# A change to a kernel

A Trainium2 kernel in raw Bass. Each change is traced through the code before it is run; then its result is given, and at the end why.

## The inputs

From the reference program:

~~~python
kernel_name = 'mk_adj_preln_d4_adj_r2_d3ab20'
~~~

The reference program's inputs, by name, type and shape:

~~~text
x: float32 [16, 512, 128]
adj: float32 [16, 512, 512]
nodemask: float32 [16, 512]
L0_gnn_W: float32 [128, 4, 32]
L0_gnn_a_src: float32 [4, 32]
L0_gnn_a_dst: float32 [4, 32]
L0_gnn_bias: float32 [128]
L1_gnn_W: float32 [7, 144, 128]
L1_gnn_W_edges: float32 [7, 16]
L1_gnn_b: float32 [512, 128]
L2_gnn_W: float32 [128, 128]
L2_gnn_b: float32 [128]
L3_gnn_gamma: float32 [128]
L3_gnn_beta: float32 [128]
L3_gnn_W_self: float32 [128, 128]
L3_gnn_W_neigh: float32 [128, 128]
~~~

## The kernel

This version passes the check below. Parts that the changes do not touch are left out, as marked.

~~~python
from contextlib import ExitStack
import concourse.bass as bass
from concourse import mybir
fp32 = mybir.dt.float32
bf16 = mybir.dt.bfloat16
ALU = mybir.AluOpType
ACT = mybir.ActivationFunctionType
AX = mybir.AxisListType
GRAPHS, N, F = 16, 512, 128
P = 128
T = N // P
HEADS = 4
# ... lines 13 to 17 left out
PARTS = 3
LN_EPS, DEG_EPS = 1e-5, 1e-8
SLOPE, SHIFT, EDGE = 0.2, 64.0, 0.5
ACT_SET = "natural_log_exp_and_others"
class Graph:
    def __init__(self, off, it=None):
        self.off, self.it, self.par = off, it, off % 2
# ... lines 25 to 29 left out
    def all(self, per):
        return self.th(per, per)
# ... lines 32 to 34 left out
    def has(self, n):
        return self.it is not None or self.off >= n
    def before(self, n):
        return Graph(self.off - n, self.it)
def of_graph(piece):
    return lambda g: None if g is None else piece(g)
def graph_kernel(nc, x, adj, nodemask, w0, a_src, a_dst, bias0, w1, w_edges, b1, w2, b2,
                 gamma, beta, w_self, w_neigh, out):
    ctx = ExitStack()
    with ctx:
        def sb(name, shape, dt=fp32):
            return ctx.enter_context(nc.sbuf_tensor(name, shape, dt))
        def sem(name):
            return ctx.enter_context(nc.semaphore(name))
        ident = sb("ident", [P, P])
# ... lines 50 to 52 left out
        w0c = sb("w0c", [P, F + 2 * HEADS])
        a_bc = sb("a_bc", [P, 2, F])
        wa_tmp = sb("wa_tmp", [P, 2, F])
        bias0_bc = sb("bias0_bc", [P, F])
        b2_bc = sb("b2_bc", [P, F])
        gamma_bc = sb("gamma_bc", [P, F])
        beta_bc = sb("beta_bc", [P, F])
        b1_sb = sb("b1_sb", [P, T, F])
        w1_sb = sb("w1_sb", [P, RELS, F])
        w1_edge = sb("w1_edge", [REL, RELS, F])
        edge_t = sb("edge_t", [REL, RELS])
        c_row = sb("c_row", [1, RELS, F])
        c_left = sb("c_left", [1, RELS * F])
        c_parts = sb("c_parts", [1, PARTS, RELS * F], bf16)
        c_rows = sb("c_rows", [P, RELS * F], bf16)
        ident_b = sb("ident_b", [P, P], bf16)
# ... lines 69 to 76 stand in the diff
        adj_tr = [sb(f"adj_tr{i}", [P, T, N]) for i in range(2)]
        x_in = [sb(f"x_in{i}", [P, T, F]) for i in range(2)]
        x1 = [sb(f"x1_{i}", [P, T, F]) for i in range(2)]
        y_out = sb("y_out", [P, T, F])
        sums = [sb(f"sums{i}", [P, 2, T]) for i in range(2)]
        deg = [sb(f"deg{i}", [P, 3, T]) for i in range(2)]
        zero_deg = [sb(f"zero_deg{i}", [P, 2, T]) for i in range(2)]
        deg_pow = [sb(f"deg_pow{i}", [P, 3, T]) for i in range(2)]
        scales = [sb(f"scales{i}", [P, 4, T]) for i in range(2)]
        sum_left = sb("sum_left", [P, 2, T])
        sum_cols = [sb(f"sum_cols{i}", [P, T, P], bf16) for i in range(2)]
        junk = sb("junk", [P, T, N], bf16)
        xb = [sb(f"xb{i}", [P, T, F]) for i in range(2)]
        st0 = sb("st0", [P, T, 6])
        mv0 = sb("mv0", [P, T, 2])
        ve0 = sb("ve0", [P, T])
# ... lines 93 to 95 left out
        h0t = sb("h0t", [P, N])
        mask = sb("mask", [P, T, N], bf16)
        nmask = sb("nmask", [P, T, N], bf16)
# ... lines 99 to 109 left out
        parts = [sb(f"part{i}", [P, T, HEADS, VAL], bf16) for i in range(PARTS)]
        pos = [sb(f"pos{i}", [P, T, N], bf16) for i in range(2)]
# ... lines 112 to 116 left out
        att = sb("att", [P, T, F])
        xe = sb("xe", [P, T, F])
        xf = sb("xf", [P, T, F])
        stl = sb("stl", [P, T, 6])
        mvl = sb("mvl", [P, T, 2])
        vel = sb("vel", [P, T])
        rstdl = sb("rstdl", [P, T])
        gl = sb("gl", [P, T, F])
        h1 = sb("h1", [P, T, F])
        h1t = sb("h1t", [P, N])
        aht = sb("aht", [P, N])
        atht = sb("atht", [P, N])
        sum_rows = sb("sum_rows", [P, N], bf16)
        x1b = sb("x1b", [P, T, F])
        best = sb("best", [P, T, F])
# ... lines 132 to 140 stand in the diff
        ve4 = sb("ve4", [P, T])
# ... lines 142 to 150 stand in the diff
        lg = sb("lg", [P, T, F])
        sp = sb("sp", [P, T, F])
        early_t = [ctx.enter_context(nc.psum_tensor(f"early_t{i}", [P, N], fp32)) for i in range(2)]
        early_a = ctx.enter_context(nc.psum_tensor("early_a", [P, 2, 512], fp32))
        late_a = [ctx.enter_context(nc.psum_tensor(f"late_a{i}", [P, 2, 512], fp32)) for i in range(2)]
        bank = [late_a[0][:, 0, :], late_a[0][:, 1, :], late_a[1][:, 0, :], late_a[1][:, 1, :]]
        gate_dve = sem("gate_dve")
        s_const = sem("s_const")
        s_adj = [sem(f"s_adj{i}") for i in range(2)]
        s_x = [sem(f"s_x{i}") for i in range(2)]
        s_store = sem("s_store")
        s_pool = sem("s_pool")
# ... lines 163 to 168 stand in the diff
        edges = sem("edges")
        nedges = sem("nedges")
        deg_in = sem("deg_in")
        deg_out = sem("deg_out")
        deg_ok = sem("deg_ok")
        cols_ok = sem("cols_ok")
        xb_ok = sem("xb_ok")
        bn0 = sem("bn0")
        pow0 = sem("pow0")
        cen0 = sem("cen0")
        h0_ok = sem("h0_ok")
        h0t_ps = sem("h0t_ps")
        h0t_sb = sem("h0t_sb")
        proj_ps = sem("proj_ps")
        hv_ok = sem("hv_ok")
# ... lines 184 to 200 left out
        num_ok = sem("num_ok")
        mean_ps = sem("mean_ps")
        end0 = sem("end0")
        bnl = sem("bnl")
        powl = sem("powl")
        cenl = sem("cenl")
        hl = sem("hl")
        sums_ps = sem("sums_ps")
        sums_sb = sem("sums_sb")
        h1t_ps = sem("h1t_ps")
        h1t_sb = sem("h1t_sb")
        hw_ps = sem("hw_ps")
        best_ok = sem("best_ok")
        x1b_ok = sem("x1b_ok")
        x2_ok = sem("x2_ok")
# ... lines 216 to 237 stand in the diff
        y_ok = sem("y_ok")
        CONST_LOADS = 13 + RELS
        block = ctx.enter_context(nc.Block())
        def run_steps(eng, step):
            step(None, None, Graph(0))
            step(None, Graph(0), Graph(1))
            with eng.Fori(0, (GRAPHS - 2) // 2) as it:
                for u in range(2):
                    step(Graph(u, it), Graph(1 + u, it), Graph(2 + u, it))
            step(Graph(GRAPHS - 2), Graph(GRAPHS - 1), None)
            step(Graph(GRAPHS - 1), None, None)
        @block.sync
        def _(sync):
            def load(g):
                if g.has(2):
                    sync.wait_ge(h1t_ps, g.before(2).th(3, 3))
                sync.dma_start(adj_in[g.par][:, :, :], adj[bass.ts(g.number(), 1), :, :].rearrange(
                    "g (t p) m -> p (g t) m", p=P)).then_inc(s_adj[g.par], 16)
# ... lines 256 to 259 left out
                sync.dma_start(x_in[g.par][:, :, :], x[bass.ts(g.number(), 1), :, :].rearrange(
                    "g (t p) f -> p (g t) f", p=P)).then_inc(s_x[g.par], 16)
            def store(g):
                sync.wait_ge(y_ok, g.all(1))
# ... lines 264 to 275 left out
        def _(pool):
            nc.gpsimd.memset(ident[:], 0.0).then_inc(s_pool, 1)
            pool.wait_ge(s_pool, 1)
            nc.gpsimd.affine_select(out=ident[:], in_=ident[:], compare_op=ALU.not_equal, fill=1.0,
                                    base=0, pattern=[[-1, P]], channel_multiplier=1).then_inc(s_pool, 1)
            nc.gpsimd.memset(half_neg[:], -0.5).then_inc(s_pool, 1)
            pool.wait_ge(s_pool, 3)
            @of_graph
            def add_bias(g):
                pool.wait_ge(s_x[g.par], g.loaded())
                if g.has(2):
                    pool.wait_ge(end0, g.before(2).all(7))
                nc.gpsimd.tensor_tensor(xb[g.par][:], x_in[g.par][:], bias0_bc[:].unsqueeze(1).broadcast_to([P, T, F]),
                                        ALU.add).then_inc(xb_ok, 1)
# ... lines 290 to 294 left out
            def degrees(g):
                pool.wait_ge(deg_in, g.all(3))
                nc.gpsimd.tensor_tensor(deg_pow[g.par][:].rearrange("p a t -> p (a t)"),
                                        deg[g.par][:].rearrange("p a t -> p (a t)"),
                                        half_neg[:], ALU.pow).then_inc(deg_out, 1)
            @of_graph
            def values(g):
# ... lines 302 to 305 left out
                for k in range(2):
                    last = nc.gpsimd.tensor_tensor(
                        val[:, :, :, k * GRP:k * GRP + HF],
                        hv[:].rearrange("p t (h f) -> p t h f", h=HEADS),
                        val[:, :, :, k * GRP + HF:k * GRP + GRP].broadcast_to([P, T, HEADS, HF]), ALU.mult)
# ... lines 311 to 318 left out
            def add_b1(g):
# ... lines 320 to 322 left out
                nc.gpsimd.tensor_tensor(x1b[:], x1[g.par][:], b1_sb[:], ALU.add).then_inc(x1b_ok, 1)
# ... lines 324 to 330 left out
                degrees(n)
                rstd(3)(g)
                rstd(1)(n)
            run_steps(nc.gpsimd, step)
        @block.scalar
        def _(act):
            nc.scalar.preload_act_table_set(ACT_SET)
            small = [
                (w0c[:, 0:F], w0.rearrange("d h f -> d (h f)")),
                (a_bc[:, 0, :], a_src.rearrange("h f -> (h f)").partition_broadcast(P)),
                (a_bc[:, 1, :], a_dst.rearrange("h f -> (h f)").partition_broadcast(P)),
                (bias0_bc[:], bias0.partition_broadcast(P)),
                (b2_bc[:], b2.partition_broadcast(P)),
                (gamma_bc[:], gamma.partition_broadcast(P)),
                (beta_bc[:], beta.partition_broadcast(P)),
# ... lines 346 to 352 stand in the diff
            for dst, src in small:
                act.dma_start(dst, src).then_inc(s_const, 16)
            for n, r in enumerate(ORDER):
                act.dma_start(w1_sb[:, n, :], w1[r, 0:F, :]).then_inc(s_const, 16)
            act.dma_start(edge_t[:], w_edges.rearrange("r d -> d r"), allow_slow_non_contiguous=True).then_inc(s_rows, 16)
            act.wait_ge(s_setup, 8)
            for row in range(2 * PARTS + 1):
                lo, hi = ((2, 4), (0, 2), (4, 7))[row // PARTS]
                act.dma_start(c_rows[row * PARTS:(row + 1) * PARTS, lo * F:hi * F],
                              c_parts[0:1, :, lo * F:hi * F]).then_inc(s_rows, 16)
            def scaled(dst, src, scale, func=ACT.Copy):
                for t in range(T):
                    last = nc.scalar.activation(dst[:, t, :], src[:, t, :], func, scale=scale[:, t:t + 1])
                return last
            @of_graph
            def adjacency(g):
                for t in range(T):
                    act.wait_ge(adj_ps, g.th(t + 1, T))
                    if t == 0:
                        if g.has(2):
                            act.wait_ge(g3_ps, g.before(2).all(1))
# ... lines 374 to 377 left out
                    nc.scalar.activation(adj_tr[g.par][:, t, :], early_t[t % 2][:], ACT.Copy,
                                         accum_out=sums[g.par][:, 0, t:t + 1]).then_inc(adj_sb, 1)
            @of_graph
            def row_sums(g):
                act.wait_ge(s_adj[g.par], g.loaded())
                if g.has(1):
                    act.wait_ge(row_sum, g.before(1).all(1))
                for t in range(T):
                    last = nc.scalar.activation(junk[:, t, :], adj_in[g.par][:, t, :], ACT.Copy,
                                                accum_out=sums[g.par][:, 1, t:t + 1])
                last.then_inc(row_sum, 1)
            @of_graph
            def hidden0(g):
# ... lines 391 to 394 left out
                scaled(h0, g0, rstd0).then_inc(h0_ok, 1)
            @of_graph
            def h0_transposed(g):
# ... lines 398 to 400 left out
                nc.scalar.copy(h0t[:], early_t[0][:]).then_inc(h0t_sb, 1)
            @of_graph
            def projected(g):
# ... lines 404 to 408 left out
                nc.scalar.copy(hv[:].rearrange("p (a b) f -> p a b f", a=2),
# ... lines 410 to 418 left out
            def weights(g):
# ... lines 420 to 423 left out
                nc.scalar.activation(val[:, :, :, GRP + HF], s_rel[:], ACT.Exp, bias=shift_c[:, 0:1],
                                     scale=SLOPE).then_inc(b_ok, 1)
# ... lines 426 to 430 left out
            def part_hi(g):
# ... lines 432 to 434 left out
                nc.scalar.copy(parts[0][:], val[:]).then_inc(hi_ok, 1)
            @of_graph
            def part_mid(g):
                act.wait_ge(rest_ok, g.all(1))
                nc.scalar.copy(parts[1][:], rest[:]).then_inc(mid_ok, 1)
            @of_graph
            def sums_across(g):
# ... lines 442 to 444 left out
                nc.scalar.copy(sum_rows[:], bank[3].bitcast(bf16)[:, 0:N]).then_inc(sums_sb, 1)
            @of_graph
            def hidden1(g):
# ... lines 448 to 451 left out
                scaled(h1, gl, rstdl).then_inc(hl, 1)
            def operand(k, dst):
                @of_graph
                def piece(g):
                    act.wait_ge(h1t_ps, g.th(k + 1, 3))
                    nc.scalar.copy(dst[:], bank[k]).then_inc(h1t_sb, 1)
                return piece
            @of_graph
            def hidden2(g):
                act.wait_ge(powl, g.th(2, 3))
                act.wait_ge(cenl, g.th(2, 3))
                if g.has(1):
                    act.wait_ge(h2t_ps, g.before(1).all(1))
                scaled(h2, gl, rstdl).then_inc(hl, 1)
            @of_graph
            def h2_transposed(g):
                act.wait_ge(h2t_ps, g.all(1))
# ... lines 469 to 506 stand in the diff
                nc.scalar.activation(mag[:], pre[:], ACT.Abs).then_inc(soft, 1)
                act.wait_ge(soft, g.th(1, 3))
                nc.scalar.activation(ex[:], mag[:], ACT.Exp, scale=-1.0).then_inc(soft, 1)
                act.wait_ge(soft, g.th(2, 3))
                nc.scalar.activation(lg[:], ex[:], ACT.Ln, bias=1.0).then_inc(soft, 1)
            act.wait_ge(s_setup, 4)
            def step(p, g, n):
                adjacency(n)
                sums_across(g)
                operand(0, h1t)(g)
                hidden0(n)
                h0_transposed(n)
                operand(1, aht)(g)
                projected(n)
                weights(n)
                operand(2, atht)(g)
                no_edges(n)
                part_hi(n)
                part_mid(n)
                softplus(p)
                row_sums(n)
# ... lines 528 to 540 stand in the diff
            V = nc.vector
            V.memset(c_rows[:], 0.0)
            V.memset(shift_c[:], SHIFT)
            V.memset(mean_w[:], 1.0 / N)
            for i in range(2):
                V.memset(sum_cols[i][:, :, 7 * PARTS:P], 0.0)
                last = V.memset(sum_cols[i][:, :, 6 * PARTS:7 * PARTS], 1.0)
            last.then_inc(s_setup, 1)
# ... lines 549 to 555 stand in the diff
            dve.wait_ge(s_setup_pe, 1)
            V.tensor_copy(w2_t[:], early_t[0][:, 0:P])
            V.tensor_copy(mask_t[:].rearrange("p g t -> p (g t)"), early_t[0][:, P:P + GRAPHS * T])
            V.tensor_copy(c_row[:].rearrange("p r f -> p (r f)"),
                          early_a[0:1, :, :].rearrange("p a n -> p (a n)")[:, 0:RELS * F]).then_inc(s_setup, 1)
            dve.wait_ge(s_setup, 3)
            c_flat = c_row[:].rearrange("p r f -> p (r f)")
            V.tensor_copy(c_parts[:, 0, :], c_flat).then_inc(s_setup, 1)
            dve.wait_ge(s_setup, 4)
            V.tensor_tensor(c_left[:], c_flat, c_parts[:, 0, :], ALU.subtract).then_inc(s_setup, 1)
            dve.wait_ge(s_setup, 5)
            V.tensor_copy(c_parts[:, 1, :], c_left[:]).then_inc(s_setup, 1)
            dve.wait_ge(s_setup, 6)
            V.tensor_tensor(c_parts[:, 2, :], c_left[:], c_parts[:, 1, :], ALU.subtract).then_inc(s_setup, 1)
            V.tensor_copy(ident_b[:], ident[:]).then_inc(s_setup, 1)
            def norm(src, g, stats, mv, ve, cen, relu, bn, per, k, cen_sig):
# ... lines 572 to 580 left out
                V.tensor_scalar(ve[:], mv[:, :, 1], LN_EPS, None, ALU.add).then_inc(bn, 1)
                for t in range(T):
                    if relu:
                        last = V.tensor_scalar(cen[:, t, :], src[:, t, :], mv[:, t, 0:1], 0.0,
                                               ALU.subtract, ALU.max)
                    else:
                        last = V.tensor_scalar(cen[:, t, :], src[:, t, :], mv[:, t, 0:1], None,
                                               ALU.subtract)
                last.then_inc(cen_sig, 1)
            @of_graph
            def norm0(g):
                dve.wait_ge(s_x[g.par], g.loaded())
                if g.has(1):
                    dve.wait_ge(h0_ok, g.before(1).all(1))
                norm(x_in[g.par], g, st0, mv0, ve0, g0, True, bn0, 3, 0, cen0)
            @of_graph
            def edge_mask(g):
                dve.wait_ge(adj_sb, g.all(T))
                if g.has(1):
                    dve.wait_ge(nedges, g.before(1).all(1))
                if g.has(1):
                    dve.wait_ge(pos_ok, g.before(1).all(HEADS))
                V.tensor_scalar(mask[:], adj_tr[g.par][:], EDGE, None, ALU.is_gt).then_inc(edges, 1)
            @of_graph
# ... lines 605 to 611 stand in the diff
                V.tensor_scalar(deg[g.par][:, 0, :], sums[g.par][:, 1, :], 1.0, DEG_EPS, ALU.add, ALU.add
                                ).then_inc(deg_in, 1)
                dve.wait_ge(deg_in, g.th(2, 3))
                V.tensor_tensor(deg[g.par][:, 1:3, :], sums[g.par][:], zero_deg[g.par][:], ALU.add
                                ).then_inc(deg_in, 1)
                cols = sum_cols[g.par][:, :, 0:6 * PARTS].rearrange("p t (a i j) -> p a t i j", a=2, i=PARTS)
                thrice = [P, 2, T, PARTS]
                if g.has(2):
                    dve.wait_ge(sums_ps, g.before(2).all(1))
                V.tensor_copy(cols[:, :, :, 0, :], sums[g.par][:].unsqueeze(3).broadcast_to(thrice)).then_inc(cols_ok, 1)
                dve.wait_ge(cols_ok, g.th(1, 4))
                V.tensor_tensor(sum_left[:], sums[g.par][:], cols[:, :, :, 0, 0], ALU.subtract).then_inc(cols_ok, 1)
                dve.wait_ge(cols_ok, g.th(2, 4))
                V.tensor_copy(cols[:, :, :, 1, :], sum_left[:].unsqueeze(3).broadcast_to(thrice)).then_inc(cols_ok, 1)
                dve.wait_ge(cols_ok, g.th(3, 4))
                V.tensor_tensor(cols[:, :, :, 2, :], sum_left[:].unsqueeze(3).broadcast_to(thrice), cols[:, :, :, 1, :],
                                ALU.subtract).then_inc(cols_ok, 1)
            @of_graph
            def scores(g):
# ... lines 631 to 643 left out
                V.tensor_scalar(neg_s[:], sd[:, :, 0, :], -1.0, None, ALU.mult).then_inc(negs_ok, 1)
            @of_graph
            def node_scales(g):
                dve.wait_ge(deg_out, g.all(1))
                sc, dp, zd = scales[g.par], deg_pow[g.par], zero_deg[g.par]
                V.tensor_tensor(sc[:, 0, :], zd[:, 0, :], dp[:, 1, :], ALU.subtract)
                V.tensor_tensor(sc[:, 1, :], dp[:, 2, :], zd[:, 1, :], ALU.subtract)
                V.tensor_tensor(sc[:, 2, :], dp[:, 0, :],
                                mask_t[:, bass.ts(g.number(), 1), :].rearrange("p g t -> p (g t)"), ALU.mult
# ... lines 653 to 658 left out
            def weights(g):
                dve.wait_ge(smax_ps, g.all(1))
                top = early_a[:, 1, 0:HEADS].unsqueeze(1).broadcast_to([P, T, HEADS])
                V.tensor_tensor(s_rel[:], sd[:, :, 0, :], top, ALU.subtract)
                V.tensor_tensor(d_top[:], sd[:, :, 1, :], top, ALU.add).then_inc(rel_ok, 1)
                dve.wait_ge(rel_ok, g.th(1, 2))
                V.tensor_scalar(d_low[:], d_top[:], SLOPE - 1.0, 0.0, ALU.mult, ALU.min).then_inc(rel_ok, 1)
            @of_graph
            def part_rest(g):
# ... lines 668 to 670 left out
                V.tensor_tensor(rest[:], val[:], parts[0][:], ALU.subtract).then_inc(rest_ok, 1)
            @of_graph
            def part_lo(g):
# ... lines 674 to 676 left out
                V.tensor_tensor(parts[2][:], rest[:], parts[1][:], ALU.subtract).then_inc(lo_ok, 1)
            def head(h):
                @of_graph
                def piece(g):
# ... lines 681 to 687 left out
                    for t in range(T):
                        last = V.scalar_tensor_tensor(pos[h % 2][:, t, :], early_t[(h + 1) % 2][:],
                                                      neg_s[:, t, h:h + 1], mask[:, t, :],
                                                      ALU.is_gt, ALU.mult)
                    last.then_inc(pos_ok, 1)
                return piece
            def pair(g, q):
# ... lines 695 to 703 left out
                for a in range(2):
                    last = V.tensor_tensor(low[:, 2 * a:2 * a + 2, :, :], acc[a][:, :, :, GRP:VAL],
                                           a2[:, 2 * a:2 * a + 2, hs].unsqueeze(3).broadcast_to([P, 2, 2, GRP]),
                                           ALU.mult)
                last.then_inc(low_ok, 1)
                dve.wait_ge(low_ok, g.th(q + 1, 2))
                for a in range(2):
                    last = V.tensor_tensor(num[:, 2 * a:2 * a + 2, hs, :], acc[a][:, :, :, 0:GRP],
                                           low[:, 2 * a:2 * a + 2, :, :], ALU.subtract)
                last.then_inc(num_ok, 1)
            @of_graph
            def attention(g):
# ... lines 716 to 719 left out
                V.tensor_tensor(den[:], num[:, :, :, HF], empty[:], ALU.add).then_inc(end0, 1)
                dve.wait_ge(mean_ps, g.all(1))
                V.tensor_tensor(xe[:].rearrange("p t (h f) -> p t h f", h=HEADS),
                                early_t[1][:, 0:F].rearrange("p (h f) -> p h f", h=HEADS).unsqueeze(1).broadcast_to(
                                    [P, T, HEADS, HF]),
                                empty[:].unsqueeze(3).broadcast_to([P, T, HEADS, HF]), ALU.mult).then_inc(end0, 1)
# ... lines 726 to 729 left out
                V.tensor_tensor(xf[:], xe[:], xb[g.par][:], ALU.add).then_inc(end0, 1)
                dve.wait_ge(end0, g.th(4, 7))
                V.tensor_tensor(att[:].rearrange("p t (h f) -> p t h f", h=HEADS), num[:, :, :, 0:HF],
                                rden[:].unsqueeze(3).broadcast_to([P, T, HEADS, HF]), ALU.mult).then_inc(end0, 1)
# ... lines 734 to 736 left out
                V.tensor_tensor(x1[g.par][:], att[:], xf[:], ALU.add).then_inc(end0, 1)
            @of_graph
            def norm1(g):
# ... lines 740 to 742 left out
                norm(x1[g.par], g, stl, mvl, vel, gl, True, bnl, 12, 0, cenl)
            def largest(t):
                @of_graph
                def piece(g):
                    dve.wait_ge(hw_ps, g.th(t + 1, T))
                    V.tensor_reduce(best[:, t, :], late_a[t % 2][:].rearrange("p a n -> p (a n)")[:, 0:RELS * F]
                                    .rearrange("p (r f) -> p f r", f=F), AX.X, ALU.max).then_inc(best_ok, 1)
                return piece
            @of_graph
            def residual1(g):
                dve.wait_ge(best_ok, g.all(T))
                dve.wait_ge(x1b_ok, g.all(1))
                V.tensor_tensor(x2[:], best[:], x1b[:], ALU.add).then_inc(x2_ok, 1)
            @of_graph
            def norm2(g):
                dve.wait_ge(x2_ok, g.all(1))
# ... lines 759 to 773 stand in the diff
                dve.wait_ge(x3_ok, g.all(1))
                dve.wait_ge(hl, g.th(2, 2))
                norm(x3, g, stl, mvl, vel, gl, True, bnl, 12, 2, cenl)
            @of_graph
            def norm4(g):
                dve.wait_ge(cenl, g.th(3, 3))
                for t in range(T):
                    last = V.bn_stats(stl[:, t, :], gl[:, t, :])
                last.then_inc(bnl, 1)
                dve.wait_ge(bnl, g.th(10, 12))
                dve.sem_inc(gate_dve, 1)
                for t in range(T):
                    last = V.bn_aggr(mv4[:, t, :], stl[:, t, :])
                last.then_inc(bnl, 1)
                dve.wait_ge(bnl, g.th(11, 12))
                V.scalar_tensor_tensor(ve4[:], vel[:], LN_EPS, mv4[:, :, 1], ALU.mult, ALU.add).then_inc(bnl, 1)
                for t in range(T):
                    last = V.scalar_tensor_tensor(xg[:, t, :], gl[:, t, :], mv4[:, t, 0:1], gamma_bc[:],
                                                  ALU.subtract, ALU.mult)
                last.then_inc(xg_ok, 1)
            @of_graph
            def affine(g):
# ... lines 796 to 802 stand in the diff
                                                  ALU.mult, ALU.add)
# ... lines 804 to 816 stand in the diff
                dve.wait_ge(pre_ok, g.all(1))
                V.scalar_tensor_tensor(sp[:], pre[:], 0.0, lg[:], ALU.max, ALU.add).then_inc(sp_ok, 1)
                dve.wait_ge(sp_ok, g.all(1))
                V.tensor_tensor(y_out[:], sp[:], x3[:], ALU.add).then_inc(y_ok, 1)
            def step(p, g, n):
                norm0(n)
                edge_mask(n)
                scores(n)
                head(0)(n)
                top_score(n)
                weights(n)
                head(1)(n)
                largest(0)(g)
                part_rest(n)
                largest(1)(g)
                part_lo(n)
                largest(2)(g)
                largest(3)(g)
                residual1(g)
                norm2(g)
# ... lines 837 to 843 stand in the diff
                residual2(g)
                norm3(g)
                norm4(g)
                affine(g)
                node_scales(n)
                attention(n)
                norm1(n)
                laplace(g)
            run_steps(nc.vector, step)
        @block.tensor
        def _(pe):
            mm, tr = nc.tensor.matmul, nc.tensor.transpose
            pe.wait_ge(s_pool, 2)
            pe.wait_ge(s_const, 16 * CONST_LOADS)
            pe.wait_ge(s_rows, 16)
            tr(early_t[0][:, 0:P], w2_in[:], ident[:])
            tr(early_t[0][:, P:P + GRAPHS * T], mask_in[:], ident[0:GRAPHS * T, 0:GRAPHS * T])
            for n, r in enumerate(ORDER):
                last = mm(early_a[0:1, n // 4, (n % 4) * F:(n % 4 + 1) * F], edge_t[:, r:r + 1], w1_edge[:, r, :],
# ... lines 863 to 866 left out
            def adjacency(g):
                pe.wait_ge(s_adj[g.par], g.loaded())
                for t in range(T):
# ... lines 870 to 877 left out
                    for i in range(T):
                        last = tr(early_t[t % 2][:, i * P:(i + 1) * P], adj_in[g.par][:, i, t * P:(t + 1) * P],
                                  ident[:])
                    last.then_inc(adj_ps, 1)
            @of_graph
            def h0_transposed(g):
                pe.wait_ge(adj_sb, g.th(3, T))
                pe.wait_ge(h0_ok, g.all(1))
                for t in range(T):
                    last = tr(early_t[0][:, t * P:(t + 1) * P], h0[:, t, :], ident[:])
                last.then_inc(h0t_ps, 1)
            @of_graph
            def project(g):
# ... lines 891 to 893 left out
                for t in range(T):
                    last = mm(early_a[:, t // 2, (t % 2) * 136:(t % 2 + 1) * 136], h0t[:, t * P:(t + 1) * P], w0c[:],
                              start=True, stop=True)
                last.then_inc(proj_ps, 1)
            def head(h):
                @of_graph
                def piece(g):
# ... lines 901 to 903 left out
                    if hh == 0:
# ... lines 905 to 910 left out
                        for i in range(T):
                            for t in range(T):
                                for n in range(PARTS):
                                    o = (i % 2) * 2 * VAL
                                    mm(early_a[:, i // 2, o:o + 2 * VAL].rearrange("p (h v) -> p h v", h=2)[:, :, GRP:VAL],
                                       nmask[:, t, i * P:(i + 1) * P], parts[n][:, t, 2 * q:2 * q + 2, GRP:VAL],
                                       start=(i % 2 == 0 and t == 0 and n == 0), stop=False, skip_group_check=True)
                    pe.wait_ge(pos_ok, g.th(h + 1, HEADS))
                    for i in range(T):
                        o = ((i % 2) * 2 + hh) * VAL
                        for t in range(T):
                            for n in range(PARTS):
                                last = mm(early_a[:, i // 2, o:o + VAL], pos[h % 2][:, t, i * P:(i + 1) * P],
                                          parts[n][:, t, h, :], start=False,
                                          stop=(i % 2 == 1 and hh == 1 and t == T - 1 and n == PARTS - 1),
                                          skip_group_check=True)
# ... lines 927 to 934 left out
            def top_rows(g):
                pe.wait_ge(smaxp_ok, g.all(1))
                pe.wait_ge(hv_ok, g.all(1))
                tr(early_a[0:HEADS, 0, 0:P], smax_p[:], ident[:]).then_inc(smaxp_ps, 1)
            @of_graph
            def top_all(g):
                pe.wait_ge(smaxt_ok, g.all(1))
                mm(early_a[:, 1, 0:HEADS], smax_t[:, 0:1].broadcast_to([HEADS, P]), ident[0:HEADS, 0:HEADS],
                   start=True, stop=True).then_inc(smax_ps, 1)
            def spread(g, h):
                if h == 0:
                    pe.wait_ge(adj_sb, g.all(T))
                elif h == 1:
                    pe.wait_ge(h0t_sb, g.all(1))
                else:
                    pe.wait_ge(pos_ok, g.th(h - 1, HEADS))
                for i in range(T):
                    last = tr(early_t[(h + 1) % 2][:, i * P:(i + 1) * P],
                              sd[:, i, 1, h:h + 1].broadcast_to([P, P]), ident[:])
                last.then_inc(dbc_ps, 1)
            @of_graph
            def finish(g):
                pe.wait_ge(pos_ok, g.th(3, HEADS))
                for t in range(T):
                    last = mm(early_t[1][:, 0:F], mean_w[:], hv[:, t, :], start=(t == 0), stop=(t == T - 1))
                last.then_inc(mean_ps, 1)
            @of_graph
# ... lines 962 to 968 stand in the diff
                pe.wait_ge(hl, g.th(1, 2))
                if g.has(1):
                    pe.wait_ge(xnt_sb, g.before(1).all(1))
                for t in range(T):
                    last = tr(bank[0][:, t * P:(t + 1) * P], h1[:, t, :], ident[:])
                last.then_inc(h1t_ps, 1)
                if g.has(1):
                    pe.wait_ge(pre_ok, g.before(1).all(1))
                pe.wait_ge(adj_sb, g.all(T))
                for t in range(T):
                    last = mm(bank[1], h1[:, t, :], adj_tr[g.par][:, t, :], start=(t == 0), stop=(t == T - 1))
                last.then_inc(h1t_ps, 1)
            @of_graph
            def norm1_tr(g):
                for t in range(T):
                    last = mm(bank[2], h1[:, t, :], adj_in[g.par][:, t, :], start=(t == 0), stop=(t == T - 1))
                last.then_inc(h1t_ps, 1)
            @of_graph
            def relations(g):
                pe.wait_ge(s_rows, 16 * 8)
                for t in range(T):
                    if t == 0:
                        pe.wait_ge(h1t_sb, g.th(3, 3))
                        pe.wait_ge(sums_sb, g.all(1))
                    elif t >= 2:
                        pe.wait_ge(best_ok, g.th(t - 1, T))
                    blk = slice(t * P, (t + 1) * P)
                    acc = late_a[t % 2]
                    mm(acc[:, 0, 0:2 * F], aht[:, blk], w1_sb[:, 0:2, :], start=True, stop=False, skip_group_check=True)
                    mm(acc[:, 0, 2 * F:4 * F], atht[:, blk], w1_sb[:, 2:4, :], start=False, stop=False, skip_group_check=True)
                    mm(acc[:, 0, :], sum_rows[:, blk], c_rows[:, 0:4 * F], start=False, stop=True, skip_group_check=True)
                    mm(acc[:, 1, 0:3 * F], h1t[:, blk], w1_sb[:, 4:7, :], start=True, stop=False)
                    mm(acc[:, 1, 0:3 * F], sum_rows[:, blk], c_rows[:, 4 * F:7 * F], start=False, stop=True
                       ).then_inc(hw_ps, 1)
            @of_graph
            def conv(g):
                pe.wait_ge(hl, g.th(2, 2))
                pe.wait_ge(best_ok, g.all(T))
# ... lines 1007 to 1053 stand in the diff
                h0_transposed(n)
                project(n)
                spread01(n)
                top_rows(n)
                norm1_tr(g)
                top_all(n)
                relations(g)
                head(0)(n)
# ... lines 1062 to 1068 stand in the diff
                norm3(g)
                laplace(g)
            run_steps(nc.tensor, step)
_INS = ["x", "adj", "nodemask", "L0_gnn_W", "L0_gnn_a_src", "L0_gnn_a_dst", "L0_gnn_bias", "L1_gnn_W",
        "L1_gnn_W_edges", "L1_gnn_b", "L2_gnn_W", "L2_gnn_b", "L3_gnn_gamma", "L3_gnn_beta",
        "L3_gnn_W_self", "L3_gnn_W_neigh"]
_OUT = ((GRAPHS, N, F), "float32")
def kernel(**inputs):
    import numpy as np
    import concourse.bacc as bacc
    from concourse.bass_utils import run_bass_kernel_spmd as run
    nc = bacc.Bacc("TRN2", target_bir_lowering=False, num_devices=1)
    arrays, args = {}, []
    for name in _INS:
        a = np.ascontiguousarray(inputs[name])
        arrays[f"in_{name}"] = a
# ... lines 1085 to 1089 left out
~~~

## The check

Each version is built for the chip and then run in the instruction-level simulator with its race detector on. The run must end, and the outputs must be finite and agree with the reference within bounds. A version can fail by a data race, a semaphore race, a deadlock, NaN or inf, wrong values, a read of memory that it has not written, or a refusal by the build. The simulator fills memory that was never written with NaN and refuses most reads of bytes that still belong to an earlier tile.

## Change 1, to the kernel above

~~~diff
--- before.py
+++ after.py
@@ -69,8 +69,11 @@
         w2_in = sb("w2_in", [P, F])
         w2_t = sb("w2_t", [P, F])
         w3_self = sb("w3_self", [P, F])
-        w3_neigh = sb("w3_neigh", [P, F])
-        w3_sum = sb("w3_sum", [P, F])
+        w3_both = sb("w3_both", [P, 2, F])
+        b2_left = sb("b2_left", [P, F])
+        b2_parts = sb("b2_parts", [P, PARTS, F], bf16)
+        b2_rows = sb("b2_rows", [P, F], bf16)
+        ones_b = sb("ones_b", [P, P], bf16)
         mask_in = sb("mask_in", [GRAPHS * T, P])
         mask_t = sb("mask_t", [P, GRAPHS, T])
         adj_in = [sb(f"adj_in{i}", [P, T, N]) for i in range(2)]
@@ -132,9 +135,7 @@
         x2 = sb("x2", [P, T, F])
         h2 = sb("h2", [P, T, F])
         h2t = sb("h2t", [P, N])
-        lin2 = sb("lin2", [P, T, F])
         y2 = sb("y2", [P, T, F])
-        ay2t = sb("ay2t", [P, N])
         r2 = sb("r2", [P, T, F])
         x3 = sb("x3", [P, T, F])
         mv4 = sb("mv4", [P, T, 2])
@@ -142,9 +143,8 @@
         xg = sb("xg", [P, T, F])
         xn = sb("xn", [P, T, F])
         xnt = sb("xnt", [P, N])
+        u3 = sb("u3", [P, T, F])
         z3 = sb("z3", [P, T, F])
-        g3t = sb("g3t", [P, N])
-        p2 = sb("p2", [P, T, F])
         pre = sb("pre", [P, T, F])
         mag = sb("mag", [P, T, F])
         ex = sb("ex", [P, T, F])
@@ -163,6 +163,7 @@
         s_setup = sem("s_setup")
         s_setup_pe = sem("s_setup_pe")
         s_rows = sem("s_rows")
+        s_b2 = sem("s_b2")
         adj_ps = sem("adj_ps")
         adj_sb = sem("adj_sb")
         row_sum = sem("row_sum")
@@ -216,22 +217,18 @@
         h2t_ps = sem("h2t_ps")
         h2t_sb = sem("h2t_sb")
         lin2_ps = sem("lin2_ps")
-        lin2_ok = sem("lin2_ok")
         y2_ok = sem("y2_ok")
         ay2_ps = sem("ay2_ps")
-        ay2_sb = sem("ay2_sb")
-        back_ps = sem("back_ps")
         r2_ok = sem("r2_ok")
         x3_ok = sem("x3_ok")
         xg_ok = sem("xg_ok")
         xn_ok = sem("xn_ok")
         xnt_ps = sem("xnt_ps")
         xnt_sb = sem("xnt_sb")
+        lap_ps = sem("lap_ps")
+        u3_ok = sem("u3_ok")
         z3_ok = sem("z3_ok")
         g3_ps = sem("g3_ps")
-        g3_sb = sem("g3_sb")
-        p3_ps = sem("p3_ps")
-        p2_ok = sem("p2_ok")
         pre_ok = sem("pre_ok")
         soft = sem("soft")
         sp_ok = sem("sp_ok")
@@ -346,7 +343,7 @@
                 (b1_sb[:], b1.rearrange("(t p) f -> p t f", p=P)),
                 (w2_in[:], w2),
                 (w3_self[:], w_self),
-                (w3_neigh[:], w_neigh),
+                (w3_both[:, 1, :], w_neigh),
                 (mask_in[:], nodemask.rearrange("g (t p) -> (g t) p", p=P)),
                 (w1_edge[:], w1[:, F:F + REL, :].rearrange("r d o -> d r o")),
             ]
@@ -469,38 +466,30 @@
                 nc.scalar.copy(h2t[:], bank[0]).then_inc(h2t_sb, 1)
             @of_graph
             def conv_in(g):
-                act.wait_ge(lin2_ok, g.all(1))
-                scaled(y2, lin2, deg_pow[g.par][:, 0, :]).then_inc(y2_ok, 1)
-            @of_graph
-            def conv_out(g):
+                act.wait_ge(lin2_ps, g.all(1))
+                scaled(y2, bank[1].rearrange("p (t f) -> p t f", t=T), deg_pow[g.par][:, 0, :]).then_inc(y2_ok, 1)
+            @of_graph
+            def conv_relu(g):
                 act.wait_ge(ay2_ps, g.all(1))
-                nc.scalar.copy(ay2t[:], bank[2]).then_inc(ay2_sb, 1)
-            @of_graph
-            def conv_relu(g):
-                act.wait_ge(back_ps, g.all(1))
                 if g.has(1):
                     act.wait_ge(x3_ok, g.before(1).all(1))
-                scaled(r2, bank[3].rearrange("p (t f) -> p t f", t=T), scales[g.par][:, 2, :],
+                scaled(r2, bank[2].rearrange("p (t f) -> p t f", t=T), scales[g.par][:, 2, :],
                        ACT.Relu).then_inc(r2_ok, 1)
-            @of_graph
-            def laplace_in(g):
-                act.wait_ge(xn_ok, g.all(1))
-                scaled(z3, xn, scales[g.par][:, 1, :]).then_inc(z3_ok, 1)
             @of_graph
             def xn_transposed(g):
                 act.wait_ge(xnt_ps, g.all(1))
                 nc.scalar.copy(xnt[:], bank[0]).then_inc(xnt_sb, 1)
             @of_graph
-            def laplace_out(g):
-                act.wait_ge(g3_ps, g.all(1))
-                nc.scalar.copy(g3t[:], bank[1]).then_inc(g3_sb, 1)
-            @of_graph
-            def laplace_scaled(g):
-                act.wait_ge(p3_ps, g.all(1))
+            def laplace_in(g):
+                act.wait_ge(lap_ps, g.all(1))
+                for t in range(T):
+                    last = nc.scalar.activation(u3[:, t, :], late_a[1][:, t // 2, (t % 2) * 2 * F + F:(t % 2 + 1) * 2 * F],
+                                                ACT.Copy, scale=scales[g.par][:, 1, t:t + 1])
+                last.then_inc(u3_ok, 1)
                 if g.has(1):
                     act.wait_ge(pre_ok, g.before(1).all(1))
-                scaled(p2, bank[3].rearrange("p (t f) -> p t f", t=T), scales[g.par][:, 0, :]
-                       ).then_inc(p2_ok, 1)
+                nc.scalar.copy(z3[:].rearrange("p (a b) f -> p a b f", a=2),
+                               late_a[1][:].rearrange("p a (b c) -> p a b c", b=2)[:, :, :, 0:F]).then_inc(z3_ok, 1)
             @of_graph
             def softplus(g):
                 act.wait_ge(pre_ok, g.all(1))
@@ -528,13 +517,10 @@
                 hidden2(g)
                 h2_transposed(g)
                 conv_in(g)
-                conv_out(g)
                 conv_relu(g)
+                xn_transposed(g)
                 laplace_in(g)
-                xn_transposed(g)
-                laplace_out(g)
                 hidden1(n)
-                laplace_scaled(g)
             run_steps(nc.scalar, step)
         @block.vector
         def _(dve):
@@ -549,7 +535,21 @@
             dve.wait_ge(s_const, 16 * CONST_LOADS)
             V.tensor_tensor(wa_tmp[:], a_bc[:], w0c[:, 0:F].unsqueeze(1).broadcast_to([P, 2, F]), ALU.mult
                             ).then_inc(s_setup, 1)
-            V.tensor_tensor(w3_sum[:], w3_self[:], w3_neigh[:], ALU.add)
+            V.tensor_tensor(w3_both[:, 0, :], w3_self[:], w3_both[:, 1, :], ALU.add)
+            V.memset(ones_b[:], 1.0)
+            V.tensor_copy(b2_parts[:, 0, :], b2_bc[:]).then_inc(s_b2, 1)
+            dve.wait_ge(s_b2, 1)
+            dve.wait_ge(s_pool, 2)
+            V.tensor_tensor(b2_left[:], b2_bc[:], b2_parts[:, 0, :], ALU.subtract).then_inc(s_b2, 1)
+            V.tensor_scalar(b2_rows[:], b2_parts[:, 0, :], ident[:, 0:1], None, ALU.mult).then_inc(s_b2, 1)
+            dve.wait_ge(s_b2, 2)
+            V.tensor_copy(b2_parts[:, 1, :], b2_left[:]).then_inc(s_b2, 1)
+            dve.wait_ge(s_b2, 4)
+            V.tensor_tensor(b2_parts[:, 2, :], b2_left[:], b2_parts[:, 1, :], ALU.subtract).then_inc(s_b2, 1)
+            V.scalar_tensor_tensor(b2_rows[:], b2_parts[:, 1, :], ident[:, 1:2], b2_rows[:], ALU.mult, ALU.add
+                                   ).then_inc(s_b2, 1)
+            dve.wait_ge(s_b2, 6)
+            V.scalar_tensor_tensor(b2_rows[:], b2_parts[:, 2, :], ident[:, 2:3], b2_rows[:], ALU.mult, ALU.add)
             dve.wait_ge(s_setup, 2)
             V.tensor_reduce(w0c[:, F:F + 2 * HEADS], wa_tmp[:].rearrange("p a (h f) -> p (a h) f", h=HEADS),
                             AX.X, ALU.add)
@@ -605,7 +605,7 @@
             def degrees(g):
                 dve.wait_ge(row_sum, g.all(1))
                 if g.has(2):
-                    dve.wait_ge(p3_ps, g.before(2).all(1))
+                    dve.wait_ge(g3_ps, g.before(2).all(1))
                 if g.has(2):
                     dve.wait_ge(deg_ok, g.before(2).all(1))
                 V.tensor_scalar(zero_deg[g.par][:], sums[g.par][:], 0.0, None, ALU.is_equal).then_inc(deg_in, 1)
@@ -759,15 +759,10 @@
                 dve.wait_ge(hl, g.th(1, 2))
                 norm(x2, g, stl, mvl, vel, gl, True, bnl, 12, 1, cenl)
             @of_graph
-            def conv(g):
-                dve.wait_ge(lin2_ps, g.all(1))
-                if g.has(1):
-                    dve.wait_ge(y2_ok, g.before(1).all(1))
-                V.tensor_tensor(lin2[:], bank[1].rearrange("p (t f) -> p t f", t=T),
-                                b2_bc[:].unsqueeze(1).broadcast_to([P, T, F]), ALU.add).then_inc(lin2_ok, 1)
-            @of_graph
             def residual2(g):
                 dve.wait_ge(r2_ok, g.all(1))
+                if g.has(1):
+                    dve.wait_ge(y_ok, g.before(1).all(1))
                 V.tensor_tensor(x3[:], x2[:], r2[:], ALU.add).then_inc(x3_ok, 1)
             @of_graph
             def norm3(g):
@@ -796,7 +791,6 @@
                 dve.wait_ge(powl, g.all(3))
                 dve.wait_ge(xg_ok, g.all(1))
                 if g.has(1):
-                    dve.wait_ge(z3_ok, g.before(1).all(1))
                     dve.wait_ge(xnt_ps, g.before(1).all(1))
                 for t in range(T):
                     last = V.scalar_tensor_tensor(xn[:, t, :], xg[:, t, :], rstdl[:, t:t + 1], beta_bc[:],
@@ -804,13 +798,16 @@
                 last.then_inc(xn_ok, 1)
             @of_graph
             def laplace(g):
-                dve.wait_ge(p2_ok, g.all(1))
+                dve.wait_ge(g3_ps, g.all(1))
+                dve.wait_ge(z3_ok, g.all(1))
                 if g.has(1):
                     dve.wait_ge(s_store, g.before(1).all(16))
                 if g.has(1):
                     dve.wait_ge(soft, g.before(1).all(3))
-                V.tensor_tensor(pre[:], p2[:], bank[2].rearrange("p (t f) -> p t f", t=T), ALU.add
-                                ).then_inc(pre_ok, 1)
+                for t in range(T):
+                    last = V.scalar_tensor_tensor(pre[:, t, :], bank[1][:, t * F:(t + 1) * F], scales[g.par][:, 0, t:t + 1],
+                                                  z3[:, t, :], ALU.mult, ALU.add)
+                last.then_inc(pre_ok, 1)
             @of_graph
             def softplus(g):
                 dve.wait_ge(soft, g.all(3))
@@ -837,7 +834,6 @@
                 softplus(p)
                 degrees(n)
                 head(2)(n)
-                conv(g)
                 if n:
                     pair(n, 0)
                 head(3)(n)
@@ -962,7 +958,7 @@
             def norm1(g):
                 pe.wait_ge(cols_ok, g.all(4))
                 if g.has(1):
-                    pe.wait_ge(p2_ok, g.before(1).all(1))
+                    pe.wait_ge(z3_ok, g.before(1).all(1))
                 for t in range(T):
                     last = tr(bank[3].bitcast(bf16)[:, t * P:(t + 1) * P], sum_cols[g.par][:, t, :], ident_b[:])
                 last.then_inc(sums_ps, 1)
@@ -1007,47 +1003,42 @@
                 for t in range(T):
                     last = tr(bank[0][:, t * P:(t + 1) * P], h2[:, t, :], ident[:])
                 last.then_inc(h2t_ps, 1)
+                mm(bank[1], ones_b[:], b2_rows[:].unsqueeze(1).broadcast_to([P, T, F]), start=True, stop=False,
+                   skip_group_check=True)
                 pe.wait_ge(h2t_sb, g.all(1))
                 for t in range(T):
-                    last = mm(bank[1][:, t * F:(t + 1) * F], h2t[:, t * P:(t + 1) * P], w2_t[:], start=True, stop=True)
+                    last = mm(bank[1][:, t * F:(t + 1) * F], h2t[:, t * P:(t + 1) * P], w2_t[:], start=False,
+                              stop=(t == T - 1), skip_group_check=True)
                 last.then_inc(lin2_ps, 1)
             @of_graph
             def conv_product(g):
                 pe.wait_ge(y2_ok, g.all(1))
-                for t in range(T):
-                    mm(bank[2], y2[:, t, :], adj_tr[g.par][:, t, :], start=(t == 0), stop=False, skip_group_check=True)
-                for t in range(T):
-                    last = mm(bank[2][:, t * P:(t + 1) * P], y2[:, t, :], ident[:], start=False, stop=(t == T - 1),
-                              skip_group_check=True)
+                for i in range(T):
+                    own = bank[2][:, i * F:(i + 1) * F]
+                    for t in range(T):
+                        mm(own, adj_tr[g.par][:, t, i * P:(i + 1) * P], y2[:, t, :], start=(t == 0), stop=False)
+                    last = mm(own, ident[:], y2[:, i, :], start=False, stop=True)
                 last.then_inc(ay2_ps, 1)
-            @of_graph
-            def back(g):
-                pe.wait_ge(ay2_sb, g.all(1))
-                for t in range(T):
-                    last = tr(bank[3][:, t * P:(t + 1) * P], ay2t[:, t * P:(t + 1) * P], ident[:])
-                last.then_inc(back_ps, 1)
             @of_graph
             def norm3(g):
                 pe.wait_ge(xn_ok, g.all(1))
                 for t in range(T):
                     last = tr(bank[0][:, t * P:(t + 1) * P], xn[:, t, :], ident[:])
                 last.then_inc(xnt_ps, 1)
-                pe.wait_ge(z3_ok, g.all(1))
-                pe.wait_ge(lin2_ok, g.all(1))
-                for t in range(T):
-                    last = mm(bank[1], z3[:, t, :], adj_tr[g.par][:, t, :], start=(t == 0), stop=(t == T - 1))
-                last.then_inc(g3_ps, 1)
             @of_graph
             def laplace(g):
                 pe.wait_ge(xnt_sb, g.all(1))
-                pe.wait_ge(ay2_sb, g.all(1))
-                for t in range(T):
-                    mm(bank[2][:, t * F:(t + 1) * F], xnt[:, t * P:(t + 1) * P], w3_sum[:], start=True, stop=True)
-                pe.wait_ge(g3_sb, g.all(1))
                 pe.wait_ge(r2_ok, g.all(1))
                 for t in range(T):
-                    last = mm(bank[3][:, t * F:(t + 1) * F], g3t[:, t * P:(t + 1) * P], w3_neigh[:], start=True, stop=True)
-                last.then_inc(p3_ps, 1)
+                    last = mm(late_a[1][:, t // 2, (t % 2) * 2 * F:(t % 2 + 1) * 2 * F], xnt[:, t * P:(t + 1) * P],
+                              w3_both[:], start=True, stop=True)
+                last.then_inc(lap_ps, 1)
+                pe.wait_ge(u3_ok, g.all(1))
+                for i in range(T):
+                    for t in range(T):
+                        last = mm(bank[1][:, i * F:(i + 1) * F], adj_tr[g.par][:, t, i * P:(i + 1) * P], u3[:, t, :],
+                                  start=(t == 0), stop=(t == T - 1))
+                last.then_inc(g3_ps, 1)
             def step(p, g, n):
                 adjacency(n)
                 norm1(g)
@@ -1062,7 +1053,6 @@
                 head(1)(n)
                 conv(g)
                 conv_product(g)
-                back(g)
                 head(2)(n)
                 head(3)(n)
                 finish(n)
~~~

### Trace

1. Hunks in order.
 - SBUF: `w3_neigh`, `w3_sum`, `lin2`, `ay2t`, `g3t`, `p2` go; `w3_both`, `b2_left`, `b2_parts`, `b2_rows`, `ones_b`, `u3` come.
 - Semaphores: `lin2_ok`, `ay2_sb`, `back_ps`, `g3_sb`, `p3_ps`, `p2_ok` go; `s_b2`, `lap_ps`, `u3_ok` come.
 - `w_neigh` is loaded into `w3_both[:, 1, :]`.
 - Scalar engine: `conv_in` reads bank 1, `conv_relu` reads bank 2, and `laplace_in` makes `u3` and `z3` from `late_a[1]`. `conv_out`, `laplace_out` and `laplace_scaled` go.
 - Vector engine: setup of the three-part b2. `degrees` waits on `g3_ps`, `conv` goes, `residual2` gains a `y_ok` wait, `affine` loses its `z3_ok` wait, and `laplace` reads bank 1.
 - Tensor engine: `norm1` waits `z3_ok`; bias matmul in `conv`; `conv_product` output is untransposed; `back` goes; `laplace` writes banks 2 and 3, then bank 1.

2. Space per partition. Out: 4 x 2048 + 1024 = 9216 bytes. In: 1024 + 512 + 768 + 256 + 256 + 2048 = 4864. It shrinks. `CONST_LOADS` is unaffected, because the load list keeps its length.

3. Setup chain on `s_b2`. Copy of part 0 gives 1, `b2_left` gives 2, first `b2_rows` gives 3, part 1 gives 4, part 2 gives 5, second `b2_rows` gives 6. Are the same-engine reads covered? The Trainium skill's Vector page says the pipeline drain does not make a read-after-write safe, so each needs a wait. `b2_left` and first `b2_rows` read part 0 after wait 1. Part 1 reads `b2_left` after wait 2. Part 2 and the second `b2_rows` read parts up to 4 and rows at 3, after wait 4. The last reads 5 and 6 after wait 6. All are covered. `ident` is read after `dve.wait_ge(s_pool, 2)`, the increment of `affine_select`.

4. Values. `ident[:, 0:1]` is 1 on partition 0 only, so rows hold hi, mid, lo on partitions 0, 1, 2 and zero elsewhere, each exact in bf16. `ones_b` transposed times `b2_rows` gives hi+mid+lo on each of 128 output partitions. Moving size is T*F = 512, one bank, both operands bf16. Correct.

5. Does the tensor engine see the final `b2_rows` and `w3_both[:, 0, :]`, whose writes carry no increment? They precede, on a strict FIFO engine, later instructions that increment `s_setup`, and much later `best_ok`, which `conv(g)` waits for with `pe.wait_ge(best_ok, g.all(T))`. Ordered.

6. Accumulation in bank 1. The bias matmul has start=True over the whole 2 KiB bank, setting every bit; the four `h2t` matmuls with start=False add on 128-column slices. Stop comes only on the last slice; the replaced `conv_product` in the passing code opened a whole bank and closed it on a slice the same way, with `skip_group_check`. Bank 1's earlier readers include `largest(2)`, covered by `best_ok`, and the `aht` copy, covered by `h1t_sb` in `relations`.

7. `conv_in` waits `lin2_ps`. Removed with `lin2_ok` is the indirect order from `node_scales(g)`, which had waited `deg_out(g)`. Is `deg_pow` still ordered? `lin2_ps` follows the tensor engine's `best_ok(g)` wait, whose increments come in the step after `node_scales(g)`. Yes. Overwriting `y2`: `lin2_ps(g)` is issued after `conv_product(g-1)`, and matmuls complete in program order.

8. `conv_product`. out[n,f] = sum_j adj_tr[j,n] y2[j,f], plus `ident` times `y2[:, i, :]`. Formerly this was computed transposed and then turned back. Same value. Groups for i = 0..3 are finished one after another, so the next start=True clears bits of a completed group only. Bank 2's previous content was read by `best_ok` time. `conv_relu` waits `ay2_ps`.

9. `laplace` on the tensor engine. t=0: bank 2 columns 0:256; t=1: bank 2, 256:512; t=2, 3: bank 3 likewise. Each is start and stop, without accumulation. Bank 2's reader `r2` is awaited through `r2_ok`; bank 3's through `best_ok`. `u3` slices: t=0 128:256, t=1 384:512, the `w_neigh` halves. The `z3` view takes columns 0:128 of each 256, with a the bank and b = t%2, so t = 2a+b. Correct halves.
 Then bank 1 gets A times `u3`; its reader `conv_in` was awaited by `y2_ok`. pre = sc0 * (A(sc1 * xn Wn)) + xn(Ws+Wn) equals the old formula, since row scaling commutes with the right product.

10. Bank conflicts. After `u3_ok`, the scalar engine copies banks 2 and 3 while the tensor engine writes bank 1: different banks. The vector engine reads bank 1 after `g3_ps`. Next step: `norm1` writes bank 3 after `z3_ok(g-1)`, bank 0 after `xnt_sb(g-1)`, bank 1 after `pre_ok(g-1)`, and bank 2 in `norm1_tr` later. `z3_ok` also follows the `u3` reads on that FIFO engine. All guarded.

11. Buffers reused. `u3(g)`: written after `lap_ps(g)`, which follows the matmuls of g-1. `z3(g)`: after `pre_ok(g-1)`. `xn`: its only reader is now the transposes, awaited by `xnt_ps`, so dropping `z3_ok` exposes nothing. `xnt`: written after `xnt_ps(g)`, later than `laplace(g-1)`. `scales[:, 0]` is read on the vector engine; its write was a step earlier, and `g3_ps` depends on `best_ok` increments after it. `adj_tr` of g-2 is freed by `g3_ps`, whose increment is now the last product that reads it, and `act.wait_ge(g3_ps, g.before(2).all(1))` holds the overwrite.

12. Deadlock? End of step: vector does `affine(g)`, `node_scales(n)`, `attention(n)`, `norm1(n)`, `laplace(g)`. Tensor does `finish(n)`, `norm3(g)`, `laplace(g)`. Scalar does `xn_transposed(g)`, `laplace_in(g)`, `hidden1(n)`. `xn_ok` -> `xnt_ps` -> `xnt_sb` -> `lap_ps` -> `u3_ok` -> `g3_ps` -> `pre_ok` runs without a backward edge; `attention(n)` needs `finish(n)`, issued before `norm3(g)`. The new `y_ok(g-1)` wait in `residual2(g)`: with g=1, value 1 comes from `softplus(p=0)` earlier in the same step; with g=0 it is skipped; with g=15, value 15 comes from `softplus(14)`. In the loop's middle it is the same. No cycle.

13. Left-out lines could still name a removed semaphore; nothing printed does, so no finding rests there.

14. Forecast: no fault survives. The riskiest access is the tensor engine's reuse of bank 1 across bias, laplace product and the next step's `norm1`; it is closed by `y2_ok` and `pe.wait_ge(pre_ok, g.before(1).all(1))`. The version is expected to pass.

Verdict before the run: it passes the check (chance of passing: 90 in 100).

### Result

The version passed the check. It also gave the right result on a Trainium2 chip.

## Why change 1 passed

A near version failed with a data race:

~~~text
RaceCondition: Single-core race (core 0)
READ(ident) without proper synchronization with prior op WRITE(ident) which is Pool instruction #7, but this READ is only synchronized with Pool instructions through #4.
Prior Instruction I-124 :  PL TensorScalarAffineSelect out=[dt.float32@ident_set:[[128, 128], [1, 128]]] in=[R[Pool_val_1065353216_125], dt.float32@ident_set:[[128, 128], [1, 128]]] base=0 pattern=[[-1, 128]] channel_multiplier=1 compare_op=AluOpType.not_equal fill_value=nan  update:S[s_pool]++1
[cut]
~~~

From that version to this one:

~~~diff
--- before.py
+++ after.py
@@ -540,4 +540,5 @@
             V.tensor_copy(b2_parts[:, 0, :], b2_bc[:]).then_inc(s_b2, 1)
             dve.wait_ge(s_b2, 1)
+            dve.wait_ge(s_pool, 2)
             V.tensor_tensor(b2_left[:], b2_bc[:], b2_parts[:, 0, :], ALU.subtract).then_inc(s_b2, 1)
             V.tensor_scalar(b2_rows[:], b2_parts[:, 0, :], ident[:, 0:1], None, ALU.mult).then_inc(s_b2, 1)
@@ -761,4 +762,6 @@
             def residual2(g):
                 dve.wait_ge(r2_ok, g.all(1))
+                if g.has(1):
+                    dve.wait_ge(y_ok, g.before(1).all(1))
                 V.tensor_tensor(x3[:], x2[:], r2[:], ALU.add).then_inc(x3_ok, 1)
             @of_graph
~~~

The easiest place to break was the new b2 setup on the Vector engine. `V.tensor_scalar(b2_rows[:], b2_parts[:, 0, :], ident[:, 0:1], ...)` reads `ident`, which the Pool engine builds with a memset and then `affine_select`. The earlier `s_const` wait counts DMA loads and the `s_b2` waits count Vector work, so neither orders that read after Pool. `dve.wait_ge(s_pool, 2)` does: the first memset raises `s_pool` to 1 and `affine_select` to 2.

The near version lacks this wait. Its message names a READ of `ident` against the WRITE by `TensorScalarAffineSelect`, Pool instruction #7, with synchronization only through #4. The reader is not named in the printed part; it is likely that first `tensor_scalar` into `b2_rows`. The deciding rule, engines ordered only through semaphores, is in the Trainium skill's architecture page, and the message applies it. The Tensor engine's own reads of `ident` were already behind `pe.wait_ge(s_pool, 2)`.

The near version also lacks the `y_ok` wait before `x3` is rewritten. `softplus` reads `x3` earlier on the same engine. The message does not mention `x3`, and no run of a version lacking only that wait is shown.

The trace in hindsight. The forecast was right. Step 3 decided it: it tied the `ident` read to `dve.wait_ge(s_pool, 2)` and to the increment of `affine_select`, the order whose absence the near version's run reports. The recount agrees: 9216 bytes out, 4864 in, `s_b2` running 1 to 6, and `u3` slices 128:256 and 384:512. 

Step 12 tested the new `y_ok` wait only for deadlock and did not ask what it protects, the read of `x3` in `softplus`. Step 14 ranked bank 1 as riskiest, while the near version broke at `ident`. Step 13 left open a removed semaphore in unprinted lines; the clean build and run settle that.

To carry over. When setup code on one engine gains a read of a constant that another engine builds, check that the reading engine waits on that builder's semaphore, or on an increment of an engine that has itself waited on it; here the waits for DMA loads and for its own work do not cover it.
